# A change to a kernel

A Trainium2 kernel in raw Bass. Each change is traced through the code before it is run; then its result is given, and at the end why.

## The inputs

The reference program's inputs, by name, type and shape:

~~~text
x: float32 [2, 192, 64, 64]
L0_conv_w_qkv: float32 [576, 192]
L0_conv_b_qkv: float32 [576]
L0_conv_w_dw: float32 [576, 1, 3, 3]
L0_conv_b_dw: float32 [576]
L0_conv_w_proj: float32 [192, 192]
L0_conv_b_proj: float32 [192]
L0_conv_temperature: float32 [4, 1, 1]
L1_conv_ln_w: float32 [192]
L1_conv_ln_b: float32 [192]
L1_conv_Wq: float32 [192, 192]
L1_conv_Wk: float32 [192, 192]
L1_conv_Wv: float32 [192, 192]
L1_conv_w1: float32 [1]
L1_conv_w2: float32 [1]
~~~

## The kernel

This version passes the check below. Parts that the changes do not touch are left out, as marked.

~~~python
from contextlib import ExitStack
import concourse.bass as bass
from concourse import mybir
F32 = mybir.dt.float32
F16 = mybir.dt.float16
F32R = mybir.dt.float32r
ALU = mybir.AluOpType
ACT = mybir.ActivationFunctionType
AX_X = mybir.AxisListType.X
B, C, HH, WW = 2, 192, 64, 64
N = HH * WW
HEADS, HD = 4, 48
CT, CP = 2, 96
P = 128
HALF = 64
KR = HALF + HD
CH = 512
NCH = N // CH
KT = N // P
NB = 1024
NBL = N // NB
# ... lines 22 to 24 left out
SPLIT = 256.0
# ... lines 26 to 49 left out
def layer0(nc, x, z_dram, w_qkv, vecs, temperature, consts, ss_dram, rn_dram, den_dram, o_dram):
    with ExitStack() as ctx:
        def sb(name, shape, dt=F32, scope=None):
            return (scope or ctx).enter_context(nc.sbuf_tensor(name, shape, dt))
        def psum(name, shape):
            return ctx.enter_context(nc.psum_tensor(name, shape, F32))
        def sem(name):
            return ctx.enter_context(nc.semaphore(name))
# ... lines 58 to 69 left out
        mhalf = sb("mhalf", [P, 2, KT])
# ... lines 71 to 112 left out
        ps_s = psum("ps_s", [P, 2, NB])
# ... lines 114 to 125 left out
        powed = sem("powed")
# ... lines 127 to 167 left out
        FAR = 5
        NCONST = 3
        with nc.Block() as block:
            @block.sync
            def _(sp):
# ... lines 173 to 179 left out
                sp.dma_start(temp[:, :], temperature.partition_broadcast(P)).then_inc(const_in, 16)
# ... lines 181 to 192 left out
                def denominators(g, j):
                    at = NBL * g + j
                    sp.wait_ge(acc_free, at + 3)
                    sp.dma_start(den_dram[bass.ds(g, 1), j * NB:(j + 1) * NB].rearrange("o (h n) -> (o h) n", h=2),
                                 acc_s[HD::HALF, :]).then_inc(den_out, 16)
                    sp.wait_ge(den_out, 16 * (at + 1))
# ... lines 199 to 202 left out
                def store_block(g, j):
# ... lines 204 to 208 left out
                    sp.sem_inc(o_stored, 1)
# ... lines 210 to 217 left out
                def norms_out(k):
# ... lines 219 to 221 left out
                    for h in range(2):
                        sp.dma_start(sq[h * HALF:h * HALF + HD, :],
                                     rn_dram[h:h + 1, :].partition_broadcast(HD)).then_inc(rn_in, 16)
# ... lines 225 to 247 left out
                sp.sem_inc(o_stored, 2)
                sp.sem_inc(rn_in, 32)
# ... lines 250 to 270 left out
                for c in range(4):
                    cols = slice(c * NB, (c + 1) * NB)
                    for h in range(2):
                        sp.dma_start(sq[h * HALF:h * HALF + HD, cols],
                                     rn_dram[h:h + 1, cols].partition_broadcast(HD)).then_inc(rn_first[c], 16)
# ... lines 276 to 326 left out
            def _(pool):
# ... lines 328 to 334 left out
                pool.memset(mhalf[:, :, :], -0.5).then_inc(zero_set, 1)
# ... lines 336 to 338 left out
                def prepare(k, convs):
# ... lines 340 to 344 left out
                    pool.tensor_tensor(nry[:, :, :], nrm[:, :, :], mhalf[:, :, :], ALU.pow).then_inc(powed, 1)
                    for c in range(4):
                        pool.wait_ge(unit_op, 8 * k + 2 * c + 2)
                        pool.tensor_tensor(lo[:, c % 2, :], u[:, :], hi[:, c % 2, :], ALU.subtract).then_inc(lo_done, 1)
                pool.wait_ge(gn_powed, 1)
                pool.wait_ge(gn_pow_asked, 1)
                pool.tensor_tensor(gy[:, :], var[:, :], half_g[:, :], ALU.pow).then_inc(gn_powed, 1)
                pool.wait_ge(zero_set, 3)
                pool.wait_ge(root_asked, 1)
                pool.tensor_tensor(root[:, :], root[:, :], half_t[:, :], ALU.pow).then_inc(rooted, 1)
                pool.wait_ge(gn1_op, 6)
                pool.tensor_tensor(gy1[:, :], var1[:, :], half_g[:, :], ALU.pow).then_inc(gn1_pow, 1)
# ... lines 357 to 361 left out
                pool.tensor_scalar(gt1[:, :], gt1[:, :], -0.5, 1.5, ALU.mult, ALU.add).then_inc(gn1_pow, 1)
# ... lines 363 to 372 left out
            def _(act):
                def head(slot, g):
                    act.wait_ge(cur_set, g + 1)
                    for a in range(STEPS):
# ... lines 377 to 379 left out
                        act.activation(prob[:, a % PR, :], ps_s[:, a % 2, :], ACT.Exp,
                                       bias=cur[:, slot:slot + 1], scale=1.0 / SPLIT).then_inc(exped, 1)
                def evac_project(slot, c, conv_needed):
# ... lines 383 to 388 left out
                    act.activation(pad[:, rows, 1:WW + 1], ps_h[0:KR, n % 2, :].rearrange("p (r c) -> p r c", c=WW),
                                   ACT.Identity, bias=vec[0:KR, slot, 0:1]).then_inc(help_free, 1)
# ... lines 391 to 394 left out
                def evac_sums(q):
                    n = 8 if q == 0 else 14
                    act.wait_ge(help_full, n + 1)
                    act.activation(ss[:, q, :], ps_h[:, n % 2, :], ACT.Copy).then_inc(help_free, 1)
                def high(c):
# ... lines 400 to 402 left out
                    act.activation(hi[:, c % 2, :], u[:, :], ACT.Copy).then_inc(unit_op, 1)
                def evac_far(c):
                    at = c - FAR
                    act.wait_ge(far_full, at + 1)
                    act.activation(vv[:, c * CH:(c + 1) * CH], ps_s[0:KR, at // 2, at % 2 * CH:(at % 2 + 1) * CH],
                                   ACT.Identity, bias=vec[0:KR, 1, 10:11]).then_inc(far_out, 1)
                act.sem_inc(exped, 2)
                act.wait_ge(gn_op, 10)
                for h in range(2):
                    cols = slice(h * N // 2, (h + 1) * N // 2)
                    act.activation(xin[:, 1, cols], xin[:, 1, cols], ACT.Identity,
                                   bias=shift[:, 1:2], scale=gy[:, 1:2]).then_inc(z_high, 1)
# ... lines 415 to 420 left out
                for tap in range(TAPS):
                    act.activation(diag[:, tap, :], ident[0:KR, 0:KR], ACT.Copy,
                                   scale=vec[0:KR, 1, 1 + tap:2 + tap]).then_inc(diag_set, 1)
# ... lines 424 to 430 left out
                act.activation(away1[:, :], ps_a[0:CP, 1, 0:CT], ACT.Copy, scale=-1.0 / N).then_inc(gn1_op, 1)
# ... lines 432 to 437 left out
                act.activation(var1[:, :], ps_a[0:CP, 1, 8:8 + CT], ACT.Identity, bias=tiny[:, 0:1],
                               scale=1.0 / N).then_inc(gn1_op, 1)
# ... lines 440 to 446 left out
                for t in range(CT):
                    act.activation(shift1[:, t:t + 1], away1[:, t:t + 1], ACT.Copy, scale=gy1[:, t:t + 1]).then_inc(gn1_op, 1)
                act.wait_ge(gn1_op, 8)
                for t in range(CT):
                    act.activation(xin[:, CT + t, :], xin[:, CT + t, :], ACT.Identity,
                                   bias=shift1[:, t:t + 1], scale=gy1[:, t:t + 1]).then_inc(z1_made, 1)
# ... lines 453 to 460 left out
                act.activation(nry[:, :, :], nrm[:, :, :], ACT.Sqrt).then_inc(powed, 1)
# ... lines 462 to 474 left out
            def _(pe):
# ... lines 476 to 531 left out
                for c in range(FAR, 8):
                    at = c - FAR
# ... lines 534 to 622 left out
            def _(dve):
                def full(n):
                    dve.wait_ge(help_full, n + 1)
                def evac_project(slot, c, use):
# ... lines 627 to 629 left out
                    dve.tensor_scalar(pad[:, rows, 1:WW + 1], ps_h[0:KR, bank, :].rearrange("p (r c) -> p r c", c=WW),
                                      vec[0:KR, slot, 0:1], None, ALU.add).then_inc(help_free, 1)
# ... lines 632 to 656 left out
                def norms(k):
                    dve.wait_ge(norm_asked, k + 1)
                    dve.wait_ge(powed, k + 1)
# ... lines 660 to 665 left out
                    dve.scalar_tensor_tensor(out=nry[:, :, :], in0=nrt[:, :, :], scalar=1.5, in1=nry[:, :, :],
                                             op0=ALU.add, op1=ALU.mult).then_inc(norm_op, 1)
# ... lines 668 to 694 left out
                def copy_acc(g, j):
                    dve.wait_ge(pv_done, STEPS * g + KT * (j + 1))
                    dve.wait_ge(o_op, NBL * g + j + 1)
                    dve.tensor_copy(acc_s[:, :], ps_a[:, j % 2, :]).then_inc(acc_free, 1)
                def finish(g, j):
                    at = NBL * g + j
                    dve.wait_ge(acc_free, at + 3)
                    dve.wait_ge(den_in, 32 * (at + 1))
                    dve.reciprocal(rden[:, :], rden[:, :]).then_inc(den_over, 1)
                    dve.wait_ge(den_over, at + 1)
                    dve.wait_ge(o_stored, at + 1)
                    dve.tensor_tensor(o_s[:, j % 2, :], acc_s[:, :], rden[:, :], ALU.mult).then_inc(o_op, 1)
                dve.sem_inc(acc_free, 2)
                dve.sem_inc(o_op, 1)
# ... lines 709 to 728 left out
                dve.tensor_tensor(var[:, :], mv[:, :, 1], dev[:, :], ALU.add).then_inc(gn_asked, 1)
                dve.wait_ge(gn_full, 2)
                dve.wait_ge(gn_asked, 2)
                dve.tensor_scalar(var[:, :], ps_a[0:CP, 0, 8:8 + CT], 1e-5, None, ALU.add).then_inc(gn_pow_asked, 1)
# ... lines 733 to 739 left out
                for h in range(2):
                    cols = slice(h * N // 2, (h + 1) * N // 2)
                    dve.tensor_scalar(xin[:, 0, cols], xin[:, 0, cols], mean[:, 0:1], gy[:, 0:1],
                                      ALU.subtract, ALU.mult).then_inc(z_low, 1)
# ... lines 744 to 749 left out
                dve.tensor_scalar(tabs[:, :], tabs[:, :], -1.0, SAFE, ALU.mult, ALU.add).then_inc(vstep, 1)
# ... lines 751 to 781 left out
                def low(c):
                    dve.wait_ge(unit_op, 2 * c + 2)
                    dve.tensor_tensor(lo[:, c % 2, :], u[:, :], hi[:, c % 2, :], ALU.subtract).then_inc(lo_done, 1)
# ... lines 785 to 790 left out
                dve.wait_ge(powed, 1)
# ... lines 792 to 875 left out
def layer1(nc, x, o_dram, weights, consts, m_dram, r_dram, res_dram, q_dram, out):
    with ExitStack() as ctx:
        def sb(name, shape, dt=F32, scope=None):
            return (scope or ctx).enter_context(nc.sbuf_tensor(name, shape, dt))
        def psum(name, shape):
            return ctx.enter_context(nc.psum_tensor(name, shape, F32))
        def sem(name):
            return ctx.enter_context(nc.semaphore(name))
        QB = 1024
        NQ = N // QB
# ... lines 886 to 892 stand in the diff
        RT = 2 * C // P
        QT = 4
# ... lines 895 to 898 left out
        vb = sb("vb", [P, N])
        rn = sb("rn", [P, N])
        sqr = [vb, rn]
        v_hl = sb("v_hl", [P, KT, 2 * C], F16)
# ... lines 903 to 907 left out
        pvec = sb("pvec", [CP, CT, 3])
# ... lines 909 to 912 left out
        meanm = sb("meanm", [CP, CP])
        ident = sb("ident1", [P, P])
        stats = sb("stats", [CP, CT, NCH, 6])
# ... lines 916 to 924 stand in the diff
        sums = sb("sums", [P, 2, NQ])
        fac = sb("fac", [P, 2, NQ])
# ... lines 927 to 942 left out
        with ExitStack() as first:
            xg = sb("xg", [CP, CT, N], F32, first)
            o_buf = sb("o_buf", [CP, 4, CT, CH], F32, first)
            x_buf = sb("x_buf", [CP, 4, CT, CH], F32, first)
            sq_buf = sb("sq_buf", [CP, 2, CT, CH], F32, first)
        kst = sb("kst", [P, RT, N], F16)
        with ExitStack() as second:
            xs = sb("xs", [CP, 2, 2, CT, CH], F16, second)
            qst = sb("qst", [CP, 2, 2, CT, CH], F16, second)
        at_hi = sb("at_hi", [P, 2, KT, P], F16)
        at_lo = sb("at_lo", [P, 2, KT, P], F16)
        p_hi = sb("p_hi", [P, N], F16)
# ... lines 955 to 958 left out
        ps_s = psum("ps_s1", [P, 2, QB])
        ps_t = psum("ps_t1", [P, 2, CH])
        ps_o = psum("ps_o1", [P, 2 * CH])
        const_in = sem("const_in1")
        chunk_in = [sem(f"chunk_in{i}") for i in range(4)]
        s_full = sem("s_full")
        s_free = sem("s_free")
# ... lines 966 to 968 left out
        wqk_set = sem("wqk_set")
        pow_asked = sem("pow_asked1")
        powed = sem("powed1")
        g_ready = sem("g_ready")
        g_made = sem("g_made")
        xg_made = sem("xg_made")
# ... lines 975 to 985 stand in the diff
        k_in = [sem(f"k_in{i}") for i in range(2)]
        ph_made = sem("ph_made")
# ... lines 988 to 1007 left out
        ob_made = sem("ob_made")
        res_in = [sem(f"res_in{i}") for i in range(2)]
# ... lines 1010 to 1016 stand in the diff
            def _(sp):
                for dst, src in ((wp, weights["wp"]), (wq, weights["wq"]), (wk, weights["wk"]), (wv, weights["wv"])):
                    sp.dma_start(dst[:, :, :], src).then_inc(const_in, 16)
                sp.dma_start(pvec[:, :, :], weights["pvec"]).then_inc(const_in, 16)
                sp.dma_start(mixw[:, :], weights["mix"].partition_broadcast(P)).then_inc(const_in, 16)
                sp.dma_start(group[:, :], consts["group"]).then_inc(const_in, 16)
                sp.dma_start(meanm[:, :], consts["mean"]).then_inc(const_in, 16)
                sp.dma_start(ident[:, :], consts["ident"]).then_inc(const_in, 16)
                def image(b):
                    if b:
                        sp.wait_ge(w_done, NG * RB * b)
                    for c in range(NCH):
                        s = c % 4
                        if c >= 4:
                            sp.wait_ge(stat, (STAT + NCH) * b + c - 3)
                        cols = slice(c * CH, (c + 1) * CH)
                        for buf, src in ((o_buf, o_dram[b]), (x_buf, x[b])):
                            sp.dma_start(buf[:, s, :, :],
                                         src[:, cols].rearrange("(t p) n -> p t n", p=CP)).then_inc(chunk_in[s], 16)
                    for c in range(NCH):
# ... lines 1037 to 1050 stand in the diff
                        s = c % 2
                        sp.wait_ge(xh_made, NCH * b + c + 1)
                        for tile, to, part, t, frm, n in ((0, 0, 0, 0, 0, 96), (0, 96, 0, 1, 0, 32), (1, 0, 0, 1, 32, 64),
# ... lines 1054 to 1056 left out
                            sp.dma_start(kst[to:to + n, tile, cols], xs[frm:frm + n, s, part, t, :]).then_inc(k_in[s], 16)
                    def store_q(c):
                        cols = slice(c * CH, (c + 1) * CH)
# ... lines 1060 to 1075 left out
                    def load_q(row, s):
                        sp.wait_ge(s_full, b * USE + PRO + NQ * (row - 1))
# ... lines 1078 to 1088 left out
                    def turn_chunk(row, s, c, first=False):
                        cols = slice(c * QB, (c + 1) * QB)
# ... lines 1091 to 1117 left out
                        sp.wait_ge(ot_out[s], 16 * RB // 2 * (b + 1))
                for b in range(B):
                    image(b)
# ... lines 1121 to 1139 stand in the diff
                                           xs[:, c % 2, 0, :, :], ALU.subtract).then_inc(xl_made, 1)
                    def high(row, s, c):
                        if not 0 <= row < RB:
                            return
                        cols = slice(c * QB, (c + 1) * QB)
# ... lines 1145 to 1148 left out
                    def low(row, s, c):
                        if not 0 <= row < RB:
                            return
                        cols = slice(c * QB, (c + 1) * QB)
                        pool.wait_ge(hi_made[c], RB * b + row + 1)
                        pool.tensor_tensor(p_lo[:, cols], prob[s][:, cols], p_hi[:, cols], ALU.subtract).then_inc(lo_made[c], 1)
# ... lines 1155 to 1162 left out
                        slot(t, t % 2)
            @block.scalar
            def _(act):
# ... lines 1166 to 1198 stand in the diff
                        return b or not isinstance(row, int) or row >= n
                    def relu(row, s, c):
                        if not live(row):
                            return
                        cols = slice(c * QB, (c + 1) * QB)
# ... lines 1204 to 1206 left out
                        act.activation(sqr[s][:, cols], neg[:, c, :], ACT.Relu, scale=-1.0).then_inc(relued[c], 1)
                    def square(row, s, c):
                        if not live(row):
                            return
                        cols = slice(c * QB, (c + 1) * QB)
                        act.wait_ge(mx_op, MX * (RB * b + row) + MX)
                        act.wait_ge(relued[c], RB * b + row + 1)
                        act.activation(sqr[s][:, cols], sqr[s][:, cols], ACT.Square, scale=inv[:, s:s + 1]).then_inc(squared[c], 1)
                    def exp_piece(row, s, c):
# ... lines 1216 to 1220 left out
                        act.activation(prob[s][:, c * QB:(c + 1) * QB], neg[:, c, :], ACT.Exp,
                                       bias=nbias[:, s, c:c + 1], scale=-1.0,
                                       accum_out=sums[:, s, c:c + 1]).then_inc(exped[c], 1)
                    def factors(row, s):
# ... lines 1225 to 1227 left out
                        act.activation(fac[:, s, :], nbias[:, s, :], ACT.Exp,
                                       bias=nbmin[:, s:s + 1], scale=-1.0).then_inc(fac_made, 1)
                    def high(row, s, c):
# ... lines 1231 to 1236 left out
                        act.activation(p_hi[:, cols], prob[s][:, cols], ACT.Copy).then_inc(hi_made[c], 1)
# ... lines 1238 to 1263 left out
            def _(pe):
# ... lines 1265 to 1270 left out
                for b in range(B):
                    n = [0]
                    def pair_free():
                        n[0] += 1
                        pe.wait_ge(s_free, b * PRO + n[0])
                        return (n[0] - 1) % 2
                    if b:
                        pe.wait_ge(s_taken, NQ * RB * b)
                    for c in range(NCH):
                        s = c % 4
                        pe.wait_ge(chunk_in[s], 32 * (2 * b + c // 4 + 1))
                        i = pair_free()
                        for o in range(CT):
                            for t in range(CT):
                                ins = pe.matmul(ps_s[0:CP, i, o * CH:(o + 1) * CH], wp[:, t, o * CP:(o + 1) * CP],
                                                o_buf[:, s, t, :], start=(t == 0), stop=(t == CT - 1))
                        ins.then_inc(s_full, 1)
                    if not b:
                        pe.wait_ge(reach_op, REACH)
                        for t in range(CT):
                            pe.matmul(ps_t[0:CP, 0, 0:C], meanm[:, :], g[:, t, 0:C], start=(t == 0), stop=(t == CT - 1))
                        for o in range(CT):
                            for t in range(CT):
                                ins = pe.matmul(ps_t[0:CP, 1, o * 8:o * 8 + 2], g[:, t, o * CP:(o + 1) * CP], meanm[:, 0:2],
# ... lines 1295 to 1299 left out
                                            start=True, stop=True)
                        ins.then_inc(reach_full, 1)
# ... lines 1302 to 1324 stand in the diff
                                ins = pe.matmul(ps_s[0:CP, i, o * CH:(o + 1) * CH], wqk[:, t, o * CP:(o + 1) * CP],
                                                g[:, t, c * CH:(c + 1) * CH], start=(t == 0), stop=(t == CT - 1))
                        ins.then_inc(s_full, 1)
                        i = pair_free()
                        for m in range(4):
                            for t in range(CT):
# ... lines 1331 to 1336 stand in the diff
                            pe.wait_ge(qs_in[s], 16 * (RB // 2 * b + j + 1))
                        if h == 0:
                            if first and c < 2:
                                pe.wait_ge(s_free, b * PRO + 2 + PRO)
                            else:
                                pe.wait_ge(s_taken, NQ * (RB * b + row) + c - 1)
                        cols = slice(u * CH, (u + 1) * CH)
                        terms = [(0, 0), (2, 0), (1, 1), (3, 1), (0, 2)]
                        for t, (qt, ktile) in enumerate(terms):
                            ins = pe.matmul(ps_s[:, c % 2, h * CH:(h + 1) * CH], qs[:, s, qt, :], kst[:, ktile, cols],
                                            start=(t == 0), stop=(t == len(terms) - 1))
                        if h == 1:
                            ins.then_inc(s_full, 1)
                    def weigh_group(row, s, u, first=False):
# ... lines 1351 to 1354 left out
                        for m in range(GR):
                            kt = u * GR + m
                            for t, (a, wide) in enumerate(((at_hi, 2 * C), (at_lo, C))):
                                ins = pe.matmul(ps_o[:, s * CH:s * CH + wide], a[:, s, kt, :], v_hl[:, kt, 0:wide],
                                                start=(kt == 0 and t == 0), stop=(kt == KT - 1 and t == 1))
# ... lines 1360 to 1391 left out
            def _(dve):
                dve.sem_inc(s_free, 2)
# ... lines 1394 to 1403 left out
                dve.tensor_scalar(mix[:, 5:6], mix[:, 5:6], 1e-30, None, ALU.max).then_inc(pow_asked, 1)
                dve.wait_ge(pow_asked, 1)
                dve.wait_ge(powed, 2)
# ... lines 1407 to 1411 left out
                dve.tensor_scalar(wqk[:, :, :], ps_o[0:CP, 0:CT * C].rearrange("p (t c) -> p t c", t=CT), mix[0:CP, 7:8], None,
# ... lines 1413 to 1419 left out
                reach_step(dve.scalar_tensor_tensor(out=reach[:, :, 0:2], in0=pvec[:, :, 1:3], scalar=-1.0, in1=pvec[:, :, 1:3],
                                                    op0=ALU.mult, op1=ALU.max))
                reach_step(dve.scalar_tensor_tensor(out=reach[:, :, 2:3], in0=reach[:, :, 0:1], scalar=FARTHEST,
                                                    in1=reach[:, :, 1:2], op0=ALU.mult, op1=ALU.add))
# ... lines 1424 to 1429 left out
                def fit_weights():
                    dve.wait_ge(reach_full, 1)
                    dve.tensor_scalar(lift[:, :, 0:1], reach[:, :, 2:3], 1e-30, 1.0 / SPAN, ALU.max, ALU.mult)
                    dve.tensor_copy(rrow[:, :], ps_t[:, 1, HALF:HALF + C])
                    reach_step(dve.tensor_scalar(scale_v[:, :], ps_t[0:CP, 0, 0:C], 1e-30, C / SPAN, ALU.max, ALU.mult))
                    dve.reciprocal(lift[:, :, 1:2], lift[:, :, 0:1])
                    dve.reciprocal(scale_v[:, :], scale_v[:, :])
                    reach_step(dve.tensor_tensor(krow[:, :], rrow[:, :], ps_t[:, 0, C:2 * C], ALU.mult))
                    reach_step(dve.tensor_reduce(top[:, 0:1], krow[:, :], AX_X, ALU.max))
                    reach_step(dve.tensor_scalar(top[:, 1:2], top[:, 0:1], 1e-30, 1.0 / SPAN, ALU.max, ALU.mult))
                    dve.reciprocal(top[:, 2:3], top[:, 1:2])
                    reach_step(dve.tensor_scalar(mtmp[:, 0:1], mix[:, 7:8], -GAIN, None, ALU.mult))
                    reach_step(dve.reciprocal(top[:, 3:4], mtmp[:, 0:1]))
                    dve.scalar_tensor_tensor(out=mix[:, 6:7], in0=mix[:, 6:7], scalar=-1.0 / SPAN, in1=top[:, 1:2],
                                             op0=ALU.mult, op1=ALU.mult)
# ... lines 1445 to 1450 stand in the diff
                        dve.scalar_tensor_tensor(out=wv[:, t, :], in0=wv[:, t, :], scalar=lift[:, t, 0:1], in1=scale_v[:, :],
                                                 op0=ALU.mult, op1=ALU.mult)
                        ins = dve.tensor_scalar(unscale[:, t:t + 1], ps_t[0:CP, 1, t * 8:t * 8 + 1], 1e-30, C / SPAN,
                                                ALU.max, ALU.mult)
                    ins.then_inc(wqk_set, 1)
                    dve.wait_ge(wqk_set, 1)
                for b in range(B):
                    n = [0]
                    st = [(STAT + NCH) * b]
                    def full():
                        n[0] += 1
                        dve.wait_ge(s_full, b * USE + n[0])
                        return (n[0] - 1) % 2
# ... lines 1464 to 1467 left out
                    for c in range(NCH):
                        s = c % 4
                        cols = slice(c * CH, (c + 1) * CH)
                        i = full()
                        for t in range(CT):
                            ins = dve.scalar_tensor_tensor(out=xg[:, t, cols], in0=ps_s[0:CP, i, t * CH:(t + 1) * CH],
                                                           scalar=pvec[:, t, 0:1], in1=x_buf[:, s, t, :],
                                                           op0=ALU.add, op1=ALU.add)
                        ins.then_inc(s_free, 1)
                        dve.wait_ge(s_free, b * PRO + 2 + n[0])
                        for t in range(CT):
                            ins = dve.bn_stats(stats[:, t, c, :], xg[:, t, cols])
# ... lines 1480 to 1483 left out
                    stat_step(dve.tensor_copy(gst[:, 0, :], mv[:, :, 0]))
                    dve.wait_ge(f_full, 1 + FUSE * b + 1)
                    stat_step(dve.tensor_tensor(gst[:, 1, :], gst[:, 0, :], ps_o[0:CP, 0:CT], ALU.subtract))
                    stat_step(dve.tensor_copy(gst[:, 0, :], ps_o[0:CP, 0:CT]))
                    stat_step(dve.tensor_tensor(gst[:, 1, :], gst[:, 1, :], gst[:, 1, :], ALU.mult))
# ... lines 1489 to 1557 stand in the diff
                        if not live(row):
                            return
                        at = MX * (RB * b + row)
                        dve.wait_ge(s_full, b * USE + PRO + NQ * row + c + 1)
                        if b or not isinstance(row, int) or row:
                            dve.wait_ge(exped[c], RB * b + row)
                        dve.tensor_scalar(neg[:, c, :], ps_s[:, c % 2, :], mix[:, 6:7], None, ALU.mult, ALU.min,
                                          accum_out=nbias[:, s, c:c + 1]).then_inc(mx_op, 1)
                        dve.wait_ge(mx_op, at + c + 1)
                        dve.sem_inc(s_taken, 1)
                        if c == NQ - 1:
                            dve.tensor_reduce(nbmin[:, s:s + 1], nbias[:, s, :], AX_X, ALU.min).then_inc(mx_op, 1)
                            dve.wait_ge(mx_op, at + NQ + 1)
                            dve.tensor_scalar(m1[:, s:s + 1], nbmin[:, s:s + 1], 1.0 / GAIN, top[:, 3:4], ALU.mult, ALU.min).then_inc(mx_op, 1)
                            dve.wait_ge(mx_op, at + NQ + 2)
                            dve.reciprocal(inv[:, s:s + 1], m1[:, s:s + 1]).then_inc(mx_op, 1)
                    def coefficients(row, s):
                        if not live(row):
                            return
                        at = CO * (RB * b + row)
# ... lines 1578 to 1582 left out
                        dve.wait_ge(c_op, at + 1)
                        dve.scalar_tensor_tensor(out=part[:, :], in0=fac[:, s, :], scalar=back[:, s:s + 1], in1=sums[:, s, :],
                                                 op0=ALU.mult, op1=ALU.mult, accum_out=total[:, :]).then_inc(c_op, 1)
                        dve.wait_ge(c_op, at + 2)
                        dve.reciprocal(total[:, :], total[:, :]).then_inc(c_op, 1)
                        dve.wait_ge(c_op, at + 3)
                        dve.tensor_scalar(coef[:, s, :], fac[:, s, :], total[:, 0:1], mix[:, 4:5], ALU.mult, ALU.mult).then_inc(c_op, 1)
                        dve.wait_ge(c_op, at + 4)
                    def combine(row, s, c):
# ... lines 1592 to 1595 left out
                        dve.scalar_tensor_tensor(out=prob[s][:, cols], in0=prob[s][:, cols], scalar=coef[:, s, c:c + 1],
                                                 in1=sqr[s][:, cols], op0=ALU.mult, op1=ALU.add).then_inc(p_made[c], 1)
                    def copy_output(row, s):
# ... lines 1599 to 1604 left out
                        dve.scalar_tensor_tensor(out=ob[:, :], in0=ps_o[:, s * CH:s * CH + C], scalar=back[:, s:s + 1],
                                                 in1=ob_lo[:, :], op0=ALU.mult, op1=ALU.add).then_inc(ob_made, 1)
# ... lines 1607 to 1638 left out
def build(nc, a, out):
# ... lines 1640 to 1645 left out
    m_dram = nc.dram_tensor("m_scratch", [1, N], F32, kind="Internal").ap()
    r_dram = nc.dram_tensor("r_scratch", [1, N], F32, kind="Internal").ap()
# ... lines 1648 to 1701 left out
~~~

## The check

Each version is built for the chip and then run in the instruction-level simulator with its race detector on. The run must end, and the outputs must be finite and agree with the reference within bounds. A version can fail by a data race, a semaphore race, a deadlock, NaN or inf, wrong values, a read of memory that it has not written, or a refusal by the build. The simulator fills memory that was never written with NaN and refuses most reads of bytes that still belong to an earlier tile. The race detector takes semaphore waits and drains, with what follows from them, as order. Queue order serves between TensorE's matmuls and transposes, except in the row-tile case below; on another engine it does not order a compute instruction's write after an earlier compute instruction's read, whatever the distance. It also counts as data races, when nothing orders them, two engines on one PSUM bank and 32-partition quadrant, reads included; two matmuls from different row tiles of one tiling mode into one bank and quadrant; and two Pool instructions in which different Q7 cores both read or both write the same 16 partitions, the cores being counted from each operand's start partition. A wait on an engine's compute instruction covers its earlier compute instructions. Most reads of SBUF or PSUM bytes last written under another tensor's name are refused, padding included.

## Change 1, to the kernel above

~~~diff
--- before.py
+++ after.py
@@ -886,7 +886,7 @@
         RB = KT
         GR = 4
         NG = KT // GR
-        PRO = 8 * 3 + 16
+        PRO = NCH + 2 * NCH
         USE = PRO + RB * NQ
         MX, CO = NQ + 3, 4
         KC = KT // NQ
@@ -916,9 +916,7 @@
         mv = sb("mv", [CP, CT, 2])
         gst = sb("gst", [CP, 5, CT])
         mhalf = sb("mhalf1", [P, KT])
-        tv = sb("tv", [P, KT])
-        ty = sb("ty", [P, KT])
-        tt = sb("tt", [P, KT])
+        eps2 = sb("eps2", [CP, 1])
         neg = sb("neg", [P, NQ, QB])
         nbias = sb("nbias", [P, 2, NQ])
         nbmin = sb("nbmin", [P, 2])
@@ -975,11 +973,11 @@
         res_out = sem("res_out")
         dev_made = sem("dev_made")
         sq_made = sem("sq_made1")
-        v_out = sem("v_out")
-        v_in = sem("v_in")
-        tok = sem("tok")
-        r_out = sem("r_out")
-        r_in = sem("r_in")
+        mean_full = sem("mean_full")
+        var_full = sem("var_full")
+        root_made = sem("root_made")
+        root_op = sem("root_op")
+        x_done = sem("x_done")
         ln_op = sem("ln_op")
         xh_made = sem("xh_made")
         xl_made = sem("xl_made")
@@ -1010,7 +1008,7 @@
         ot_made = sem("ot_made")
         ot_out = [sem(f"ot_out{i}") for i in range(2)]
         NCONST = 9
-        STAT, TOK, LN = 8, 4, 4 * NCH
+        STAT = 8
         FUSE = 2
         with nc.Block() as block:
             @block.sync
@@ -1037,14 +1035,6 @@
                         sp.wait_ge(xg_made, NCH * b + c + 1)
                         cols = slice(c * CH, (c + 1) * CH)
                         sp.dma_start(res_dram[b, :, cols].rearrange("(t p) n -> p t n", p=CP), xg[:, :, cols]).then_inc(res_out, 16)
-                    sp.wait_ge(s_free, b * PRO + 2 + 24)
-                    sp.dma_start(m_dram, vb[0:1, :]).then_inc(v_out, 16)
-                    sp.wait_ge(v_out, 16 * b + 16)
-                    sp.dma_start(tv[:, :], m_dram.rearrange("o (p t) -> (o p) t", p=P)).then_inc(v_in, 16)
-                    sp.wait_ge(tok, TOK * b + 4)
-                    sp.dma_start(r_dram.rearrange("o (p t) -> (o p) t", p=P), ty[:, :]).then_inc(r_out, 16)
-                    sp.wait_ge(r_out, 16 * b + 16)
-                    sp.dma_start(rn[0:CP, :], r_dram.partition_broadcast(CP)).then_inc(r_in, 16)
                     sp.wait_ge(res_out, 16 * NCH * (b + 1))
                     def place_k(c):
                         cols = slice(c * CH, (c + 1) * CH)
@@ -1121,19 +1111,18 @@
             @block.gpsimd
             def _(pool):
                 pool.memset(spread[:, :], 1.0)
+                pool.memset(eps2[:, :], 2e-5)
                 pool.memset(mhalf[:, :], -0.5).then_inc(powed, 1)
                 pool.wait_ge(powed, 1)
                 pool.wait_ge(pow_asked, 1)
                 pool.tensor_tensor(mix[:, 6:7], mix[:, 5:6], mhalf[:, 0:1], ALU.pow).then_inc(powed, 1)
                 for b in range(B):
-                    pool.wait_ge(pow_asked, 2 * b + 2)
+                    pool.wait_ge(pow_asked, b + 2)
                     pool.tensor_tensor(gst[:, 3, :], gst[:, 2, :], mhalf[0:CP, 0:CT], ALU.pow).then_inc(powed, 1)
-                    pool.wait_ge(g_made, CT * b + CT)
                     for c in range(NCH):
+                        pool.wait_ge(g_made, 2 * CT * b + CT * (1 + c // 4))
                         cols = slice(c * CH, (c + 1) * CH)
                         pool.tensor_tensor(xg[:, :, cols], xg[:, :, cols], g[:, :, cols], ALU.add).then_inc(xg_made, 1)
-                    pool.wait_ge(pow_asked, 2 * b + 3)
-                    pool.tensor_tensor(ty[:, :], tv[:, :], mhalf[:, :], ALU.pow).then_inc(powed, 1)
                     for c in range(NCH):
                         pool.wait_ge(xh_made, NCH * b + c + 1)
                         pool.tensor_tensor(xs[:, c % 2, 1, :, :], g[:, :, c * CH:(c + 1) * CH],
@@ -1166,33 +1155,50 @@
                 act.wait_ge(const_in, 16 * NCONST)
                 act.activation(mix[:, 0:2], mixw[:, :], ACT.Exp).then_inc(mix_exp, 1)
                 for b in range(B):
-                    for c in range(NCH):
+                    def square_dev(c):
                         act.wait_ge(dev_made, NCH * b + c + 1)
                         if c >= 2:
-                            act.wait_ge(s_full, b * USE + 16 + c - 1)
+                            act.wait_ge(var_full, NCH * b + c - 1)
                         act.activation(sq_buf[:, c % 2, :, :], g[:, :, c * CH:(c + 1) * CH], ACT.Square).then_inc(sq_made, 1)
+                    def first_root(c):
+                        cols = slice(c * CH, (c + 1) * CH)
+                        act.wait_ge(var_full, NCH * b + c + 1)
+                        act.activation(rn[0:CP, cols], ps_o[0:CP, CH:2 * CH], ACT.Ln, bias=eps2[:, 0:1],
+                                       scale=2.0).then_inc(root_made, 1)
+                        act.wait_ge(root_made, 2 * (NCH * b + c) + 1)
+                        act.activation(rn[0:CP, cols], rn[0:CP, cols], ACT.Exp, scale=-0.5).then_inc(root_made, 1)
                     def high_x(c):
-                        act.wait_ge(ln_op, LN * b + 4 * c + 4)
+                        cols = slice(c * CH, (c + 1) * CH)
+                        for t in range(CT):
+                            act.wait_ge(ln_op, CT * (NCH * b + c) + t + 1)
+                            act.activation(g[:, t, cols], g[:, t, cols], ACT.Identity, bias=pvec[:, t, 2:3]).then_inc(x_done, 1)
+                        act.wait_ge(x_done, CT * (NCH * b + c) + CT)
                         if c >= 2:
                             act.wait_ge(k_in[c % 2], 6 * 16 * (NCH // 2 * b + c // 2))
-                        act.activation(xs[:, c % 2, 0, :, :], g[:, :, c * CH:(c + 1) * CH], ACT.Copy).then_inc(xh_made, 1)
-                    def high_qv(c):
-                        u = 24 + 2 * c
+                        act.activation(xs[:, c % 2, 0, :, :], g[:, :, cols], ACT.Copy).then_inc(xh_made, 1)
+                    def high_q(c):
+                        u = NCH + 2 * c
                         act.wait_ge(s_full, b * USE + u + 1)
                         if c >= 2:
                             act.wait_ge(q_out[c % 2], 4 * 16 * (NCH // 2 * b + c // 2))
                         act.activation(qst[:, c % 2, 0, :, :], ps_s[0:CP, u % 2, :].rearrange("p (t n) -> p t n", t=CT),
                                        ACT.Copy).then_inc(ph_made, 1)
-                        u += 1
+                    def high_v(c):
+                        u = NCH + 2 * c + 1
                         act.wait_ge(s_full, b * USE + u + 1)
                         act.activation(v_hl[:, 4 * c:4 * c + 4, 0:C], ps_s[:, u % 2, :].rearrange("p (m d) -> p m d", m=4)[:, :, 0:C],
                                        ACT.Copy).then_inc(ph_made, 1)
-                    for c in range(NCH):
-                        high_x(c)
-                        if c >= 2:
-                            high_qv(c - 2)
-                    high_qv(NCH - 2)
-                    high_qv(NCH - 1)
+                    for i in range(NCH + 3):
+                        if i >= 3:
+                            high_v(i - 3)
+                        if i < NCH:
+                            square_dev(i)
+                        if 1 <= i <= NCH:
+                            first_root(i - 1)
+                        if 2 <= i <= NCH + 1:
+                            high_q(i - 2)
+                        if 1 <= i <= NCH:
+                            high_x(i - 1)
                     def live(row):
                         return not isinstance(row, int) or 0 <= row < RB
                     def past(row, n):
@@ -1302,23 +1308,24 @@
                     for j, src in enumerate((0, 2)):
                         pe.wait_ge(stat, (STAT + NCH) * b + NCH + (2 if j == 0 else 6))
                         pe.matmul(ps_o[0:CP, j * 8:j * 8 + CT], group[:, :], gst[:, src, :], start=True, stop=True).then_inc(f_full, 1)
-                    pe.wait_ge(g_made, CT * b + CT)
-                    for c in range(NCH):
-                        i = pair_free()
+                    def mean_of(c):
+                        pe.wait_ge(g_made, 2 * CT * b + CT * (1 + c // 4))
+                        if c:
+                            pe.wait_ge(dev_made, NCH * b + c)
                         for t in range(CT):
-                            ins = pe.matmul(ps_s[0:CP, i, 0:CH], meanm[:, :], g[:, t, c * CH:(c + 1) * CH],
+                            ins = pe.matmul(ps_o[0:CP, 0:CH], meanm[:, :], g[:, t, c * CH:(c + 1) * CH],
                                             start=(t == 0), stop=(t == CT - 1))
-                        ins.then_inc(s_full, 1)
-                    for c in range(NCH):
+                        ins.then_inc(mean_full, 1)
+                    def variance_of(c):
                         pe.wait_ge(sq_made, NCH * b + c + 1)
-                        i = pair_free()
+                        if c:
+                            pe.wait_ge(root_op, 3 * (NCH * b + c - 1) + 1)
                         for t in range(CT):
-                            ins = pe.matmul(ps_s[0:CP, i, 0:CH], meanm[:, :], sq_buf[:, c % 2, t, :],
+                            ins = pe.matmul(ps_o[0:CP, CH:2 * CH], meanm[:, :], sq_buf[:, c % 2, t, :],
                                             start=(t == 0), stop=(t == CT - 1))
-                        ins.then_inc(s_full, 1)
-                    pe.wait_ge(wqk_set, 1)
-                    for c in range(NCH):
-                        pe.wait_ge(ln_op, LN * b + 4 * c + 4)
+                        ins.then_inc(var_full, 1)
+                    def q_and_v(c):
+                        pe.wait_ge(x_done, CT * (NCH * b + c) + CT)
                         i = pair_free()
                         for o in range(CT):
                             for t in range(CT):
@@ -1331,6 +1338,15 @@
                                 ins = pe.matmul(ps_s[:, i, m * 256:m * 256 + C], g[:, t, (4 * c + m) * P:(4 * c + m + 1) * P],
                                                 wv[:, t, :], start=(t == 0), stop=(t == CT - 1))
                         ins.then_inc(s_full, 1)
+                    for i in range(NCH + 2):
+                        if i < NCH:
+                            mean_of(i)
+                        if 1 <= i <= NCH:
+                            variance_of(i - 1)
+                        if i == 2:
+                            pe.wait_ge(wqk_set, 1)
+                        if i >= 2:
+                            q_and_v(i - 2)
                     def score_half(row, s, j, u, first=False):
                         c, h = u // 2, u % 2
                         if u == 0:
@@ -1445,6 +1461,7 @@
                     for t in range(CT):
                         dve.tensor_scalar(pvec[:, t, 1:3], pvec[:, t, 1:3], lift[:, t, 1:2], None, ALU.mult)
                     reach_step(dve.tensor_scalar(rrow[:, :], rrow[:, :], top[:, 2:3], None, ALU.mult))
+                    dve.tensor_scalar(pvec[:, :, 1:2], pvec[:, :, 1:2], -(2.0 ** 0.5), None, ALU.mult)
                     for t in range(CT):
                         dve.scalar_tensor_tensor(out=wqk[:, t, :], in0=wqk[:, t, :], scalar=lift[:, t, 0:1], in1=rrow[0:CP, :],
                                                  op0=ALU.mult, op1=ALU.mult)
@@ -1489,69 +1506,69 @@
                     stat_step(dve.tensor_tensor(gst[:, 2, :], gst[:, 1, :], mv[:, :, 1], ALU.add))
                     dve.wait_ge(f_full, 1 + FUSE * b + 2)
                     dve.tensor_scalar(gst[:, 2, :], ps_o[0:CP, 8:8 + CT], 1e-5, None, ALU.add).then_inc(pow_asked, 1)
-                    dve.wait_ge(pow_asked, 2 * b + 2)
-                    dve.wait_ge(powed, 2 * b + 3)
+                    dve.wait_ge(pow_asked, b + 2)
+                    dve.wait_ge(powed, b + 3)
                     stat_step(dve.scalar_tensor_tensor(out=gst[:, 4, :], in0=gst[:, 2, :], scalar=-0.5, in1=gst[:, 3, :],
                                                        op0=ALU.mult, op1=ALU.mult))
                     stat_step(dve.tensor_tensor(gst[:, 4, :], gst[:, 4, :], gst[:, 3, :], ALU.mult))
                     dve.scalar_tensor_tensor(out=gst[:, 3, :], in0=gst[:, 4, :], scalar=1.5, in1=gst[:, 3, :],
                                              op0=ALU.add, op1=ALU.mult).then_inc(g_ready, 1)
                     dve.wait_ge(g_ready, b + 1)
-                    for t in range(CT):
-                        dve.tensor_scalar(g[:, t, :], xg[:, t, :], gst[:, 0, t:t + 1], gst[:, 3, t:t + 1],
-                                          ALU.subtract, ALU.mult).then_inc(g_made, 1)
-                    dve.wait_ge(g_made, CT * b + CT)
-                    for c in range(NCH):
+                    for h in range(2):
+                        cols = slice(h * N // 2, (h + 1) * N // 2)
+                        for t in range(CT):
+                            dve.tensor_scalar(g[:, t, cols], xg[:, t, cols], gst[:, 0, t:t + 1], gst[:, 3, t:t + 1],
+                                              ALU.subtract, ALU.mult).then_inc(g_made, 1)
+                    def deviate(c):
                         cols = slice(c * CH, (c + 1) * CH)
-                        i = full()
+                        dve.wait_ge(mean_full, NCH * b + c + 1)
+                        dve.wait_ge(g_made, 2 * CT * b + CT * (1 + c // 4))
                         dve.wait_ge(xg_made, NCH * b + c + 1)
                         for t in range(CT):
-                            ins = dve.tensor_tensor(g[:, t, cols], g[:, t, cols], ps_s[0:CP, i, 0:CH], ALU.subtract)
+                            ins = dve.tensor_tensor(g[:, t, cols], g[:, t, cols], ps_o[0:CP, 0:CH], ALU.subtract)
                         ins.then_inc(dev_made, 1)
+                    def second_root(c):
+                        cols = slice(c * CH, (c + 1) * CH)
+                        at = 3 * (NCH * b + c)
+                        dve.wait_ge(root_made, 2 * (NCH * b + c) + 2)
+                        dve.scalar_tensor_tensor(out=vb[0:CP, cols], in0=ps_o[0:CP, CH:2 * CH], scalar=1e-5, in1=rn[0:CP, cols],
+                                                 op0=ALU.add, op1=ALU.mult).then_inc(root_op, 1)
+                        dve.wait_ge(root_op, at + 1)
+                        dve.tensor_tensor(vb[0:CP, cols], vb[0:CP, cols], rn[0:CP, cols], ALU.mult).then_inc(root_op, 1)
+                        dve.wait_ge(root_op, at + 2)
+                        dve.scalar_tensor_tensor(out=rn[0:CP, cols], in0=vb[0:CP, cols], scalar=-1.5, in1=rn[0:CP, cols],
+                                                 op0=ALU.add, op1=ALU.mult).then_inc(root_op, 1)
+                        dve.wait_ge(root_op, at + 3)
+                    def scale_x(c):
+                        cols = slice(c * CH, (c + 1) * CH)
                         dve.wait_ge(dev_made, NCH * b + c + 1)
-                        dve.sem_inc(s_free, 1)
-                    for c in range(NCH):
-                        i = full()
-                        dve.tensor_copy(vb[0:CP, c * CH:(c + 1) * CH], ps_s[0:CP, i, 0:CH]).then_inc(s_free, 1)
-                    if not b:
-                        fit_weights()
-                    dve.wait_ge(v_in, 16 * b + 16)
-                    if b:
-                        dve.wait_ge(r_out, 16 * b)
-                    dve.tensor_scalar(tv[:, :], tv[:, :], 1e-5, None, ALU.add).then_inc(pow_asked, 1)
-                    dve.wait_ge(pow_asked, 2 * b + 3)
-                    dve.wait_ge(powed, 2 * b + 4)
-                    dve.scalar_tensor_tensor(out=tt[:, :], in0=tv[:, :], scalar=-0.5, in1=ty[:, :],
-                                             op0=ALU.mult, op1=ALU.mult).then_inc(tok, 1)
-                    dve.wait_ge(tok, TOK * b + 1)
-                    dve.tensor_tensor(tt[:, :], tt[:, :], ty[:, :], ALU.mult).then_inc(tok, 1)
-                    dve.wait_ge(tok, TOK * b + 2)
-                    dve.scalar_tensor_tensor(out=ty[:, :], in0=tt[:, :], scalar=1.5, in1=ty[:, :],
-                                             op0=ALU.add, op1=ALU.mult).then_inc(tok, 2)
-                    dve.wait_ge(r_in, 16 * b + 16)
-                    def low_qv(c):
+                        for t in range(CT):
+                            dve.scalar_tensor_tensor(out=g[:, t, cols], in0=g[:, t, cols], scalar=pvec[:, t, 1:2],
+                                                     in1=rn[0:CP, cols], op0=ALU.mult, op1=ALU.mult).then_inc(ln_op, 1)
+                    def low_q(c):
                         i = full()
                         dve.wait_ge(ph_made, 2 * (NCH * b + c) + 1)
                         dve.tensor_tensor(qst[:, c % 2, 1, :, :], ps_s[0:CP, i, :].rearrange("p (t n) -> p t n", t=CT),
                                           qst[:, c % 2, 0, :, :], ALU.subtract).then_inc(ql_made, 1)
                         dve.wait_ge(ql_made, NCH * b + c + 1)
                         dve.sem_inc(s_free, 1)
+                    def low_v(c):
                         i = full()
                         dve.wait_ge(ph_made, 2 * (NCH * b + c) + 2)
                         dve.tensor_tensor(v_hl[:, 4 * c:4 * c + 4, C:2 * C], ps_s[:, i, :].rearrange("p (m d) -> p m d", m=4)[:, :, 0:C],
                                           v_hl[:, 4 * c:4 * c + 4, 0:C], ALU.subtract).then_inc(s_free, 1)
-                    for c in range(NCH):
-                        cols = slice(c * CH, (c + 1) * CH)
-                        for t in range(CT):
-                            dve.scalar_tensor_tensor(out=g[:, t, cols], in0=g[:, t, cols], scalar=pvec[:, t, 1:2],
-                                                     in1=rn[0:CP, cols], op0=ALU.mult, op1=ALU.mult).then_inc(ln_op, 1)
-                        for t in range(CT):
-                            dve.wait_ge(ln_op, LN * b + 4 * c + 1 + t)
-                            dve.tensor_scalar(g[:, t, cols], g[:, t, cols], pvec[:, t, 2:3], None, ALU.add).then_inc(ln_op, 1)
-                        if c >= 2:
-                            low_qv(c - 2)
-                    low_qv(NCH - 2)
-                    low_qv(NCH - 1)
+                    for i in range(NCH + 3):
+                        if i >= 3:
+                            low_v(i - 3)
+                        if i < NCH:
+                            deviate(i)
+                        if i == 0 and not b:
+                            fit_weights()
+                        if 1 <= i <= NCH:
+                            second_root(i - 1)
+                            scale_x(i - 1)
+                        if 2 <= i <= NCH + 1:
+                            low_q(i - 2)
                     def live(row):
                         return not isinstance(row, int) or 0 <= row < RB
                     def maximum(row, s, c):
~~~

### Trace

1. The diff in order.
   - `PRO = NCH + 2 * NCH` (still a count).
   - `tv`, `ty`, `tt` go; `eps2 [CP, 1]` comes.
   - Semaphores `v_out`, `v_in`, `tok`, `r_out`, `r_in` go; `mean_full`, `var_full`, `root_made`, `root_op`, `x_done` come. `TOK` and `LN` go.
   - SP: the DRAM round trip through `vb`, `m_dram`, `tv`, `ty`, `r_dram`, `rn` goes.
   - Pool: memset of `eps2`, new `pow_asked` and `g_made` counts, the second pow goes.
   - Act: `square_dev`, `first_root`, `high_x`, `high_q`, `high_v` in one skewed loop.
   - PE: mean into `ps_o` bank 0, variance into bank 1, `q_and_v` skewed by two.
   - DVE: one more `pvec` scaling; `g` made in halves; `deviate`, `second_root`, `scale_x`, `low_q`, `low_v` in one skewed loop, `fit_weights` at i = 0.

2. Counts. `PRO` is 8 + 16 = 24; it was 40. The pairs taken by `pair_free` are 8 for the projection and 16 for q and v, and the frees are 8 + 16. Pair numbers for q start at u = 8 + 2c, bank 0, and for v bank 1; the DVE's `full()` runs in the order q0, v0, q1, v1. `powed`: memset 1, mix 2, then one per image, so `b + 3` fits. `pow_asked`: 1 and then one per image, so `b + 2` fits. `g_made`: 4 per image; chunk 0 asks 2 and chunk 4 asks 4, matching the halves. All agree.

3. The formula. `first_root` gives rn = (2v + 2e-5)^-0.5. `second_root` forms (v + 1e-5)·rn·rn, near 0.5, then (that − 1.5)·rn, which is minus one Newton step. Multiplying by `-(2.0 ** 0.5)` in `pvec[:, :, 1:2]` gives 1/sqrt(v + eps) times gamma. That scaling runs once, inside `fit_weights`, which runs only for b = 0. Values are right.

4. Is the new `pvec` instruction ordered after the loop that scales `pvec[:, t, 1:3]`? A `reach_step` on `rrow` stands between; its body is left out, but its use as increment plus own wait is how the chain around it reads. The wait on `wqk_set` comes before `scale_x`. Act reads `pvec[:, t, 2:3]` only after `ln_op`, later on the DVE. Closed.

5. `eps2`: written by Pool before the `mhalf` memset with `powed`. Pool waits `powed` 1, and its later pow raises `powed` to 3, which the DVE awaits before `g_made`; PE awaits that, then `var_full` reaches Act. The first read is ordered.

6. PSUM. Bank 0 of `ps_o`: `mean_of(c)` awaits `dev_made` c, so the DVE's reads of chunk c−1 are over; `mean_of(0)` awaits `g_made`, after the DVE read the group statistics. Bank 1: Act's Ln reads after `var_full`; the DVE reads after `root_made` 2c + 2, that is after the Exp that waited for the Ln; PE's next variance awaits `root_op` 3(c−1) + 1, the DVE's only read. The Trainium skill says two engines on one bank and quadrant collide, reads included; here each pair is ordered. The start flag clears only its own bank, so mean and variance groups do not disturb each other.

7. Deadlock, first trips. DVE i=0: `deviate(0)` needs `mean_full` 1; PE gives it. PE i=1: `mean_of(1)` needs `dev_made` 1, `variance_of(0)` needs `sq_made` 1 from Act i=0. Act i=1: `square_dev(1)` needs `dev_made` 2, from DVE i=1 before `second_root(0)`. Then `first_root(0)`, then `high_x(0)` after `scale_x(0)`. PE i=2 then has `x_done` 2. A middle trip, i=3: `high_v(0)` and `low_v(0)` come first on both, freeing bank 1 before v1; q1 asks s_free for 8 projections, q0 and the two seeds. Last, i=10: only `high_v(7)` and `low_v(7)`. `high_x(2)` waits on `k_in`, and `high_q(2)` on `q_out`; SP's order of `place_k` and `store_q` is partly left out, so that part stays undecided. No cycle is printed.

8. `rn` and `vb` as `sqr` buffers: in image 1 Act writes `rn` after `var_full`, behind `g_made`, behind the DVE's last `combine`. Closed.

9. Removed block: which orders went with it? The DVE used to await `r_in` before the first `ln_op`. SP issued that DMA only after `xg_made` for all eight chunks had been awaited, the residual stores issued, and `v_out`, `tok` and `r_out` passed. So `high_x(0)` came after every Pool write of `xg`. What is it behind now? `scale_x(0)` follows `deviate(1)`, which awaits `xg_made` only up to NCH·b + 2.

10. Does `high_x(0)` touch bytes of `xg`? `xs` is allocated after `first` has closed. Bytes per partition in `first`: `xg` 2·4096·4 = 32 KiB at offset 0, then `o_buf` 16 KiB, `x_buf` 16 KiB, `sq_buf` 8 KiB. After it: `kst` with RT = 384/128 = 3 is 3·4096·2 = 24 KiB, offsets 0 to 24 KiB; `xs` is 2·2·2·512·2 = 8 KiB, offsets 24 to 32 KiB. On stack reuse `xs` covers `xg[:, 1, 2048:4096]`, t = 1 of chunks 4 to 7. SP's wait on `res_out` before `place_k` fits such reuse for `kst`.

11. Follow it. `high_x(0)` writes `xs[:, 0, 0, :, :]`, 2 KiB at 24 KiB: exactly `xg[:, 1, 2048:2560]`, chunk 4. Its waits are `ln_op`, `x_done`, and for c ≥ 2 `k_in`; at c = 0 nothing more. Pool's add for chunk 4 reads and writes those bytes and raises `xg_made` to 5; the residual store of chunk 4 reads them after that. Does another wait close it? `fit_weights` delays the DVE but waits on nothing of Pool. `mean_of` and `variance_of` wait on `g_made`, `dev_made`, `sq_made`, `root_op`: none reaches chunk 4. `high_x(1)` writes the slot at 28 KiB, chunks 6 and 7, with at most `xg_made` 3 behind it. From c = 2 on, `k_in` follows `res_out` and orders the rest. So Act's writes in chunks 0 and 1 and Pool's later adds are unordered, and on a slow Pool the residual gets f16 bytes.

12. `qst` at 32 to 40 KiB lies over `o_buf`, whose readers on PE finished before `g_made`. No fault there.

13. Weighing: the roots, banks and counts hold. The one fault is the lost order between `xg` chunks 4 to 7 and `xs`; it holds on every schedule, as no wait joins them, in both images. It rests on the stack reuse of freed space, which the sizes and the `res_out` wait support. A refused read of `xg` bytes under the name `xs`, or wrong values, would be consequences of the same overlap, but the unordered pair is the expected first report: a data race.

Verdict before the run: it fails with a data race (chance of passing: 21 in 100).

### Result

The version failed with a data race.

~~~text
RaceCondition: Single-core race (core 0)
WRITE(xs) without proper synchronization with prior op READ(xg) that updates res_out to 80, but this WRITE only waited on res_out >= 0. The prior op is SDMA packets on HWDGE queue of SP (qSPDynamicHW) engines 0,1,2,3,4,5,6,7,8,9,10,11,12,13,14,15 (#839 on engine 0).
Prior Instruction I-10861 :  SP DMACopy wait:S[xg_made]>=5 out=[dt.float32@res_scratch_set+2048:[[4096, 96], [393216, 2], [1, 512]]] in=[dt.float32@xg_set+2048:[[8192, 96], [4096, 2], [1, 512]]] queue=qSPDynamicHW mode=Copy oob_is_err=True cce_op=AluOpType.bypass single_packet=False ant_dge_precooked=True  update:S[res_out]+=16
Current Instruction I-13768 : ACT Activation wait:S[x_done]>=2 out=[dt.float16@xs_set:[[4096, 96], [1, 1024]]] in=[dt.float32@gp_set:[[8192, 96], [4096, 2], [1, 512]], 0, 1, 0] func=ActivationFunctionType.Copy  update:S[xh_made]++1
~~~

## Trying a fix

Steps 9 to 11 found it: the prior op is SP's chunk 4 store (`xg_made` 5, `res_out` to 80), the writer Act's `high_x(0)`, waiting only on `x_done` 2. Act needs the image's full `res_out` before its first `xs` write, which also covers Pool's adds.

~~~diff
--- before.py
+++ after.py
@@ -1174,4 +1174,6 @@
                             act.activation(g[:, t, cols], g[:, t, cols], ACT.Identity, bias=pvec[:, t, 2:3]).then_inc(x_done, 1)
                         act.wait_ge(x_done, CT * (NCH * b + c) + CT)
+                        if c == 0:
+                            act.wait_ge(res_out, 16 * NCH * (b + 1))
                         if c >= 2:
                             act.wait_ge(k_in[c % 2], 6 * 16 * (NCH // 2 * b + c // 2))
~~~

At 16 * 8 * (b + 1) all eight stores have landed, each behind its Pool add, so every `xs` write, Pool's low part included through `xh_made`, follows. Pool's adds need only `g_made`, so no cycle forms. SP itself waits for the same count before the next image's increments, so the semaphore is ordered. The remaining risk is a second lost order, or the left-out SP sequence of `place_k` and `store_q`. Chance of passing: 82 in 100.

The patched version passed the check.

The run confirms that no reported race is left and that the wait closes no cycle with SP; the patched version was not run on a chip. The patch cures the fault: the reads finish before Act's first `xs` write. It gives up the overlap of `high_x(0)`, and of what waits behind it, with the residual stores still in flight.

## Why change 1 failed

The deciding rule is the check's: a compute instruction's write into reused SBUF bytes must be ordered, by waits or drains and what follows from them, after every earlier read and write of those bytes. Before the change `dve.wait_ge(r_in, 16 * b + 16)` held back the first `ln_op`; that load followed the residual stores on SP's queue. Within one ring a later packet's write comes after an earlier packet's read, so the load's full count likely covered the stores' reads. A chip would be exposed too: the Trainium skill's architecture page calls unsynchronized access to the same memory a real hazard, so `res_dram` could receive f16 bytes.

The trace in hindsight. The trace's forecast was right. Steps 9 to 11 decided it: the removed `r_in` wait, `xs` at 24 KiB, and `xg_made` reaching only 2. Step 11 names both the Pool add and the residual store of chunk 4; the message names the store. The race with Pool's add was not reported, and is likely.

Step 11 is false in "`high_x(1)` writes the slot at 28 KiB, chunks 6 and 7": it writes only the high part, 2 KiB, which is chunk 6. Chunk 7 lies under the part that Pool writes.

Step 10 rested on assumed stack reuse, which the result settles. Step 4 rested on the left-out `reach_step`, and step 7 left SP's `place_k` and `store_q` order undecided. The patched version passes with those lines unchanged.

To carry over. When a change removes a wait, such as one on a DMA round trip, list which later writes into reused SBUF that wait had held behind earlier reads and writes, and compute in bytes which chunks the new buffer covers.
